# A change to a kernel

A Trainium2 kernel in raw Bass. Each change is traced through the code before it is run; then its result is given, and at the end why.

## The kernel

This version passes the check below. Parts that the changes do not touch are left out, as marked.

~~~python
import concourse.bass as bass
from concourse import mybir
from contextlib import ExitStack
import math
import numpy as np
P = 128
NS, NV, MU = 64, 96, 32
ROW = NS + NV
ROWA = ROW + 1
NW = 2 * NS + 2 * MU
EDGE_S = 8
OUTW = ROWA + MU
G = 4
SPARE = 8
RING = 48
X_RING = 48
GATHER_SEMS = 16
AHEAD = 60
TAIL = 10
HANDED = 2.0 ** -8
SLOTS = 4
CHUNK = 4
ROUNDS = 2
ZEROING = 3
BATCH = 7
LOADED = 3
STAGED = 4
Y_RING = 18
EPS = 1e-5
NEIGHBORS = 16.0
CONSTANTS = {
    "ident": (P, P), "weight": (P, 2 * P), "fc_w1": (2 * EDGE_S, 2 * NS), "fc_w2": (P, NW), "lin1_a": (P, ROW),
    "lin1_b": (NS, 2 * NS), "lin2_a": (P, NS + 1 + MU), "lin2_b": (P, OUTW), "sc_a": (P, ROW), "sc_b": (P, 2 * NS),
}
def batches_of(groups, first, last):
    sizes = first + [BATCH] * ((groups - sum(first) - sum(last)) // BATCH) + last
    starts = [sum(sizes[:b]) for b in range(len(sizes))]
    return list(zip(starts, sizes))
def wait(eng, sem, count):
    if count > 0:
        eng.wait_ge(sem, count)
def gnn_program(nc, xa, x_odd, x_last, src, dst, dst_rows, ea4, ea8t, constants, acc, out):
    fp32, i32 = mybir.dt.float32, mybir.dt.int32
    ALU, ACT = mybir.AluOpType, mybir.ActivationFunctionType
    NT = dst.shape[1]
    NPAIR = NT // 2
    NG = NT // G
    NODES = NT * P
    BATCHES = batches_of(NG, [2, BATCH - 2], [])
    NB = len(BATCHES)
    LOAD_OF = [(b, i) for b, (_, count) in enumerate(BATCHES) for i in range(count)]
    STATS = batches_of(NG, [], [4, BATCH - 4])
    NK = len(STATS)
    STAT_OF = [(k, i) for k, (_, count) in enumerate(STATS) for i in range(count)]
    TAIL_FIRST, TAIL_MIDDLE, TAIL_LAST = (STATS[NK - k][0] for k in (3, 2, 1))
    def after(k):
        g, count = STATS[k]
        return g + count
    def batch_rows(t, b):
        g, count = BATCHES[b]
        return t[g * G * P:(g + count) * G * P, :].rearrange("(p j) c -> p j c", p=P)
    def x_slot(pair):
        return (pair - NPAIR) % X_RING
    def group_rows(t, s):
        b, i = LOAD_OF[s]
        return batch_rows(t, b)[:, i * G:(i + 1) * G, :]
    ZEROS = acc.shape[0] // (SPARE * P)
    acc_z = acc.rearrange("(c p k) r -> c p (k r)", p=P, k=SPARE)
    with ExitStack() as ctx:
        def sb(name, shape, dt=fp32):
            return ctx.enter_context(nc.sbuf_tensor(name, shape, dt))
        def ps(name):
            return ctx.enter_context(nc.psum_tensor(name, [P, 512], fp32))
        def sem(name):
            return ctx.enter_context(nc.semaphore(name))
        constants_sb = sb("constants_sb", [P, constants.shape[1]])
        views, column = [], 0
        for rows, columns in CONSTANTS.values():
            views.append(constants_sb[0:rows, column:column + columns])
            column += columns
        ident_sb, weight_sb, fc_w1_sb, fc_w2_sb, lin1_a_sb, lin1_b_sb, lin2_a_sb, lin2_b_sb, sc_a_sb, sc_b_sb = views
        half_pi = sb("half_pi", [P, 1])
        back = sb("back", [P, 2])
        dst_f = sb("dst_f", [P, NT])
        spare_row = sb("spare_row", [P, NT], i32)
        to_spare = sb("to_spare", [P, NT])
        ea4_sb = sb("ea4_sb", [P, NT, 4])
        src_sb = sb("src_sb", [P, NT], i32)
        row_sb = sb("row_sb", [P, NT], i32)
        dst_i = row_sb
        is_last = sb("is_last", [P, NT])
        dstrow_sb = sb("dstrow_sb", [P, ROUNDS, 2 * CHUNK + 1, P], i32)
        CS_COLUMNS = LOADED * BATCH * G * ROWA
        shared = sb("shared", [P, CS_COLUMNS + Y_RING * G * ROW])
# ... lines 95 to 97 left out
        def edge(columns):
            nonlocal at
            at += columns
            return shared[:, at - columns:at]
        comb_sb = edge(RING * 2 * ROWA).rearrange("p (s j c) -> p s j c", s=RING, j=2)
        feat_sb = edge(SLOTS * 2 * OUTW).rearrange("p (s j c) -> p s j c", s=SLOTS, j=2)
# ... lines 104 to 106 left out
        q_sb = edge(SLOTS * 2 * 4).rearrange("p (s j c) -> p s j c", s=SLOTS, j=2)
        tm_sb = edge(2 * 3 * MU).rearrange("p (j d c) -> p j d c", j=2, d=3)
        ts_sb = edge(2 * MU).rearrange("p (j c) -> p j c", j=2)
        pa_sb = edge(2 * 2 * P).rearrange("p (s j c) -> p s j c", s=2, j=2)
# ... lines 111 to 115 left out
        shift_sb = edge(2 * 2).rearrange("p (s j) -> p s j", s=2)
        e8_sb = edge(ROUNDS * CHUNK * P)[0:2 * EDGE_S, :].rearrange("p (s k e) -> p s k e", s=ROUNDS, k=CHUNK)
        XL_COLUMNS = LOADED * BATCH * G * (ROW - P)
        x_shared = sb("x_shared", [P, XL_COLUMNS + LOADED * BATCH * G * ROWA])
# ... lines 120 to 123 left out
        xnt_sb = xnt_zeros[:, 0:2 * (G + 1) * P].rearrange("p (s c) -> p s c", s=2)
        zeros = xnt_zeros[:, 0:SPARE * ROWA]
        NJ = BATCH * G
        angles = sb("angles", [P, 3, NJ])
# ... lines 128 to 143 left out
        XTZ, FPT, OC, W = (ctx.enter_context(nc.psum_tensor(n, [P, 2, 512], fp32)) for n in ("XTZ", "FPT", "OC", "W"))
        XT, Z, F, PT, OUT, COMB = XTZ[:, 0, :], XTZ[:, 1, :], FPT[:, 0, :], FPT[:, 1, :], OC[:, 0, :], OC[:, 1, :]
# ... lines 146 to 152 left out
        weights_scaled = sem("weights_scaled")
        gathered = [sem(f"gathered{s}") for s in range(GATHER_SEMS)]
        src_in = sem("src_in")
        e8_in = [sem(f"e8_in{s}") for s in range(ROUNDS)]
        dstrow_in = [sem(f"dstrow_in{s}") for s in range(ROUNDS)]
        scattered = [sem(f"scattered{j}") for j in range(2)]
        xt_ready, z_ready, f_ready, w_ready = sem("xt_ready"), sem("z_ready"), sem("f_ready"), sem("w_ready")
        prodt_ready, out_ready, comb_ready = sem("prodt_ready"), sem("out_ready"), sem("comb_ready")
        h_done, xt_copied, f_copied, pt_copied = sem("h_done"), sem("xt_copied"), sem("f_copied"), sem("pt_copied")
        out_copied, comb_copied = sem("out_copied"), sem("comb_copied")
        q_done, prod_done, feat_done = sem("q_done"), sem("prod_done"), sem("feat_done")
        row_done = sem("row_done")
        tm_done, ts_done, vq_done, same_done, spare_done = (sem(n) for n in ("tm_done", "ts_done", "vq_done", "same_done", "spare_done"))
        last_done = sem("last_done")
        xn_in = [sem(f"xn_in{s}") for s in range(LOADED)]
# ... lines 168 to 180 left out
        def _(sp):
            sp.dma_start(src_sb[:, :], src).then_inc(src_in, 16)
            sp.dma_start(constants_sb[:, :], constants).then_inc(consts, 16)
            sp.wait_ge(zeroed_tile, 1)
            for c in range(ZEROS):
                wait(sp, acc_zeroed[c % ZEROING], c // ZEROING * 16)
                sp.dma_start(acc_z[c, :, :], zeros[:, :]).then_inc(acc_zeroed[c % ZEROING], 16)
            for z in range(ZEROING):
                sp.wait_ge(acc_zeroed[z], 16 * len(range(z, ZEROS, ZEROING)))
            def ring_free(columns):
                pairs = min(NPAIR, NPAIR - X_RING + -(-columns // (2 * ROWA)))
                sp.wait_ge(xt_ready, pairs)
                sp.wait_ge(q_done, pairs)
            def load_x_last(b):
                g, count = BATCHES[b]
                if b < LOADED:
                    ring_free((b + 1) * BATCH * G * (ROW - P))
                else:
                    over, groups = BATCHES[b - LOADED]
                    sp.wait_ge(xnt_ready, over + groups)
                sp.dma_start(xl_sb[:, b % LOADED, 0:count * P], batch_rows(x_last, b).rearrange("p j c -> p (j c)")
                             ).then_inc(xl_in[b % LOADED], 16)
            def load_x(b):
                g, count = BATCHES[b]
                if b < LOADED:
                    ring_free(XL_COLUMNS + (b * BATCH + count) * G * ROWA)
                else:
                    over, groups = BATCHES[b - LOADED]
                    sp.wait_ge(x_added, over + groups)
                    sp.wait_ge(xnt_ready, over + groups)
                    sp.wait_ge(triga_done, b - LOADED + 1)
                sp.dma_start(xn_sb[:, b % LOADED, 0:count * G, :], batch_rows(xa, b)).then_inc(xn_in[b % LOADED], 16)
            def load_acc(b):
                g, count = BATCHES[b]
                if b >= LOADED:
                    over, groups = BATCHES[b - LOADED]
                    sp.wait_ge(y_done, over + groups)
                sp.dma_start(cs_sb[:, b % LOADED, 0:count * G, :], batch_rows(acc, b)).then_inc(acc_in[b % LOADED], 16)
            def store(s):
                sp.wait_ge(norm_done, s + 1)
                if s >= TAIL_FIRST:
                    sp.wait_ge(norm_pool, s + 1 - TAIL_FIRST)
                if s >= TAIL_MIDDLE:
                    sp.wait_ge(norm_dve, s + 1 - TAIL_MIDDLE)
                sp.dma_start(group_rows(out, s), y_sb[:, s % Y_RING, :, :]).then_inc(stored[s % Y_RING], 16)
            for b in range(LOADED):
                load_x_last(b)
            load_x(0)
            load_x(1)
            for j in range(2):
                sp.wait_ge(scattered[j], 16 * NPAIR)
            load_acc(0)
            load_acc(1)
            load_x(2)
            load_acc(2)
            stores = 0
            for b in range(LOADED, NB):
                load_x(b)
                load_x_last(b)
                load_acc(b)
                g, count = BATCHES[b - 1]
                while stores < g - BATCH - 5:
                    store(stores)
                    stores += 1
            for s in range(stores, NG):
                if s != NG - 2:
                    store(s)
            for s in range(Y_RING):
                sp.wait_ge(stored[s], 16 * len(range(s, NG, Y_RING)))
        @block.gpsimd
        def _(pool):
            pool.memset(zeros[:, :], 0.0).then_inc(zeroed_tile, 1)
            pool.memset(half_pi[:, :], math.pi / 2).then_inc(prep, 1)
            pool.memset(back[:, :], 1.0 / HANDED).then_inc(prep, 1)
            pool.iota(spare_row[:, :], pattern=[[0, NPAIR], [P, 2]], base=NODES, channel_multiplier=1).then_inc(prep, 1)
            def gather(n):
                g, j = n // 2, n % 2
                sem_at, slot = g % GATHER_SEMS, x_slot(g)
                if j == 0:
                    if g >= X_RING:
                        pool.wait_ge(xt_ready, g - X_RING + 1)
                        pool.wait_ge(q_done, g - X_RING + 1)
                    if g >= GATHER_SEMS:
                        pool.wait_ge(gathered[sem_at], g // GATHER_SEMS * 32)
                pool.indirect_dma_start(
                    out=x_sb[:, slot, j * ROWA:(j + 1) * ROWA], out_offset=None, in_=(xa, x_odd)[j],
                    in_offset=bass.IndirectOffsetOnAxis(ap=src_sb[:, n:n + 1], axis=0),
                ).then_inc(gathered[sem_at], 16)
            def scatter(t):
                k, j = t // 2, t % 2
                if j == 0:
                    pool.wait_ge(row_done, k + 1)
                pool.wait_ge(comb_copied, t + 1)
                if k > 0:
                    pool.wait_ge(scattered[j], 16 * k)
                pool.indirect_dma_start(
                    out=acc, out_offset=bass.IndirectOffsetOnAxis(ap=row_sb[:, t:t + 1], axis=0),
                    in_=comb_sb[:, k % RING, j, :], in_offset=None, compute_op=ALU.add,
                ).then_inc(scattered[j], 16)
            pool.wait_ge(src_in, 16)
            for n in range(2 * AHEAD):
                gather(n)
            for z in range(ZEROING):
                pool.wait_ge(acc_zeroed[z], 16 * len(range(z, ZEROS, ZEROING)))
            left, over = NT - 2 * AHEAD, NT - 2 * TAIL
            for t in range(NT):
                scatter(t)
                if t < over:
                    for n in range(t * left // over, (t + 1) * left // over):
                        gather(2 * AHEAD + n)
            def multiply_angle(b):
                g, count = BATCHES[b]
                n, slot = count * G, b % LOADED
                pool.wait_ge(acc_in[slot], (b // LOADED + 1) * 16)
                pool.wait_ge(xn_in[slot], (b // LOADED + 1) * 16)
                if b:
                    pool.wait_ge(red_done, b)
                pool.tensor_tensor(out=angles[:, 0, 0:n], in0=cs_sb[:, slot, 0:n, ROW], in1=xn_sb[:, slot, 0:n, 0],
                                   op=ALU.mult).then_inc(multiplied, 1)
            def scale_trig(b):
                n = BATCHES[b][1] * G
                pool.wait_ge(trig_done, b + 1)
                if b >= 2:
                    over, groups = BATCHES[b - 2]
                    pool.wait_ge(y_done, over + groups)
                    pool.wait_ge(times_sine, over + groups)
                attr = xn_sb[:, b % LOADED, 0:n, 0]
                for h in range(2):
                    last = pool.tensor_tensor(out=trig_a[:, b % 2, h, 0:n], in0=trig[:, b % 2, h, 0:n], in1=attr, op=ALU.mult)
                last.then_inc(triga_done, 1)
            def conv_times_sine(g):
                b, i = LOAD_OF[g]
                rows = slice(i * G, (i + 1) * G)
                if i == 0:
                    pool.wait_ge(triga_done, b + 1)
                cs = cs_sb[:, b % LOADED, rows, 0:ROW]
                sine = trig_a[:, b % 2, 1, rows].rearrange("p (g o) -> p g o", o=1).to_broadcast([P, G, ROW])
                pool.tensor_tensor(out=cs, in0=cs, in1=sine, op=ALU.mult).then_inc(times_sine, 1)
            def add_x(g):
                b, i = LOAD_OF[g]
                rows = slice(i * G, (i + 1) * G)
                cs = cs_sb[:, b % LOADED, rows, 0:ROW]
                pool.wait_ge(times_sine, g + 1)
                pool.tensor_tensor(out=cs, in0=cs, in1=xn_sb[:, b % LOADED, rows, 1:ROWA], op=ALU.add).then_inc(x_added, 1)
            def normalize_tail(g):
                k, i = STAT_OF[g]
                pool.wait_ge(shift_done, k + 1)
                for j in (2, 3) if g < TAIL_MIDDLE else (2,) if g < TAIL_LAST else (1,):
                    n, y = i * G + j, y_sb[:, g % Y_RING, j, :]
                    last = pool.tensor_scalar(y, y, rstd_mean[:, k % STAGED, 0, n:n + 1], shift[:, k % STAGED, n:n + 1],
                                              ALU.mult, ALU.add)
                last.then_inc(norm_pool, 1)
# ... lines 333 to 348 left out
        def _(pe):
            pe.wait_ge(consts, 16)
            pe.wait_ge(weights_scaled, 1)
            def combine(t):
                e, j = t // 2, t % 2
                if j == 0:
                    pe.wait_ge(feat_done, e + 1)
                    pe.wait_ge(same_done, e + 1)
                wait(pe, comb_copied, t)
                out_rows = COMB[:, j * ROWA:(j + 1) * ROWA]
                last = nc.tensor.matmul(out_rows, same_sb[:, e % SLOTS, j, 0:P], feat_sb[:, e % SLOTS, j, 0:ROWA],
# ... lines 360 to 365 left out
            for k in range(-1, NPAIR + 4):
                e, d, c, a = k - 4, k - 2, k - 1, k + 1
                if 0 <= e < NPAIR:
                    combine(2 * e)
                if 0 <= d < NPAIR:
                    pe.wait_ge(pt_copied, d + 1)
                    wait(pe, out_copied, d)
                    for j in range(2):
                        o = j * OUTW
                        nc.tensor.matmul(OUT[:, o:o + OUTW], pt_sb[:, d % 2, (2 + j) * P:(3 + j) * P],
                                         lin2_b_sb[:, :], start=True, stop=False)
                        last = nc.tensor.matmul(OUT[:, o + NV:o + OUTW], pt_sb[:, d % 2, j * P:(j + 1) * P],
                                                lin2_a_sb[:, :], start=False, stop=True)
                    last.then_inc(out_ready, 1)
                if 0 <= e < NPAIR:
                    combine(2 * e + 1)
                if 0 <= c < NPAIR:
                    pe.wait_ge(prod_done, c + 1)
                    wait(pe, pt_copied, c)
                    for j in range(2):
                        nc.tensor.transpose(PT[:, j * P:(j + 1) * P], pa_sb[:, c % 2, j, :], ident_sb[:, :])
                    for j in range(2):
                        last = nc.tensor.transpose(PT[:, (2 + j) * P:(3 + j) * P], pb_sb[:, c % 2, j, :], ident_sb[:, :])
                    last.then_inc(prodt_ready, 1)
                if 0 <= k < NPAIR:
                    pe.wait_ge(xt_copied, k + 1)
                    wait(pe, f_copied, k)
                    for j in range(2):
                        nc.tensor.matmul(F[:, j * ROW:(j + 1) * ROW], xt_sb[:, k % 2, j * P:(j + 1) * P],
                                         lin1_a_sb[:, :], start=j == 0, stop=False)
                    last = nc.tensor.matmul(F[:, 0:2 * ROW].rearrange("p (j c) -> p j c", j=2)[:, :, 0:NS],
                                            xt_sb[0:NS, k % 2, 2 * P:3 * P],
                                            lin1_b_sb[:, :].rearrange("p (j c) -> p j c", j=2), start=False, stop=True)
                    last.then_inc(f_ready, 1)
                    pe.wait_ge(h_done, k + 1)
                    wait(pe, prod_done, k)
                    for j in range(2):
                        last = nc.tensor.matmul(W[:, j, 0:NW], h_sb[j * NS:(j + 1) * NS, k % 2, :],
                                                fc_w2_sb[j * NS:(j + 1) * NS, :], start=True, stop=True)
                    last.then_inc(w_ready, 1)
                if a < NPAIR:
                    chunk = a // CHUNK
                    pe.wait_ge(e8_in[chunk % ROUNDS], (chunk // ROUNDS + 1) * 16)
                    wait(pe, h_done, a)
                    nc.tensor.matmul(Z[:, 0:P], fc_w1_sb[:, :], e8_sb[:, chunk % ROUNDS, a % CHUNK, :],
                                     start=True, stop=True).then_inc(z_ready, 1)
                    pe.wait_ge(gathered[a % GATHER_SEMS], (a // GATHER_SEMS + 1) * 32)
                    wait(pe, xt_copied, a)
                    for b, column in enumerate((1, ROWA + ROW - P, 1 + P)):
                        last = nc.tensor.transpose(XT[:, b * P:(b + 1) * P], x_sb[:, x_slot(a), column:column + P],
                                                   ident_sb[:, :])
                    last.then_inc(xt_ready, 1)
            pe.wait_ge(xt_copied, NPAIR)
            pe.wait_ge(pt_copied, NPAIR)
            pe.wait_ge(prod_done, NPAIR)
            pe.wait_ge(comb_copied, NT)
            def transposes(g, b, i):
                if i == 0:
                    pe.wait_ge(xn_in[b % LOADED], (b // LOADED + 1) * 16)
                    pe.wait_ge(xl_in[b % LOADED], (b // LOADED + 1) * 16)
                if g >= 2:
                    pe.wait_ge(xnt_copied, g - 1)
                bank = xnt_banks[g % 2]
                for j in range(G):
                    nc.tensor.transpose(bank[:, 0, j * P:(j + 1) * P], xn_sb[:, b % LOADED, i * G + j, 1:1 + P], ident_sb[:, :])
                nc.tensor.transpose(bank[:, 1, 0:P], xl_sb[:, b % LOADED, i * P:(i + 1) * P], ident_sb[:, :]).then_inc(xnt_ready, 1)
            def self_connection(g):
                pe.wait_ge(xnt_copied, g + 1)
                if g >= 2:
                    pe.wait_ge(y_done, g - 1)
                banks, xnt = sc_banks[g % 2], xnt_sb[:, g % 2, :]
                for h in range(2):
# ... lines 438 to 455 left out
        def _(act):
            act.dma_start(dst_i[:, :], dst).then_inc(idx_in, 16)
            act.dma_start(ea4_sb[:, :, :], ea4).then_inc(idx_in, 16)
            def load_scalars(c):
                wait(act, z_ready, (c - ROUNDS + 1) * CHUNK)
                act.dma_start(e8_sb[:, c % ROUNDS, :, :], ea8t[c * CHUNK:(c + 1) * CHUNK, :, :].rearrange("k r e -> r k e")
                              ).then_inc(e8_in[c % ROUNDS], 16)
            def load_rows(c):
                wait(act, same_done, (c - ROUNDS + 1) * CHUNK)
                rows = dst_rows[2 * c * CHUNK:2 * (c + 1) * CHUNK + 1, :].rearrange("(o j) e -> o j e", o=1)
                act.dma_start(dstrow_sb[:, c % ROUNDS, :, :], rows.to_broadcast([P, 2 * CHUNK + 1, P])
                              ).then_inc(dstrow_in[c % ROUNDS], 16)
            def copy_combined(t):
                e, j = t // 2, t % 2
                act.wait_ge(comb_ready, t + 1)
                if j == 0:
                    act.wait_ge(last_done, e + 1)
                if e >= RING:
                    act.wait_ge(scattered[j], 16 * (e - RING + 1))
                nc.scalar.activation(comb_sb[:, e % RING, j, :], COMB[:, j * ROWA:(j + 1) * ROWA], ACT.Copy,
                                     scale=is_last[:, t:t + 1]).then_inc(comb_copied, 1)
            CHUNKS = NPAIR // CHUNK
            for c in range(ROUNDS):
                load_scalars(c)
                load_rows(c)
            for k in range(-1, NPAIR + 4):
                e, d, c, a = k - 4, k - 2, k - 1, k + 1
                if 0 <= e < NPAIR:
                    copy_combined(2 * e)
                if 0 <= d < NPAIR:
                    act.wait_ge(out_ready, d + 1)
                    wait(act, comb_ready, 2 * (d - SLOTS + 1))
                    nc.scalar.copy(feat_sb[:, d % SLOTS, :, :], OUT[:, 0:2 * OUTW].rearrange("p (j c) -> p j c", j=2)
                                   ).then_inc(out_copied, 1)
                if 0 <= e < NPAIR:
                    copy_combined(2 * e + 1)
                    if (e + 1) % CHUNK == 0 and (e + 1) // CHUNK + 1 < CHUNKS and (e + 1) // CHUNK + 1 >= ROUNDS:
                        load_rows((e + 1) // CHUNK + 1)
                if 0 <= c < NPAIR:
                    act.wait_ge(prodt_ready, c + 1)
                    wait(act, out_ready, c - 1)
                    nc.scalar.copy(pt_sb[:, c % 2, :], PT[:, :]).then_inc(pt_copied, 1)
                if 0 <= k < NPAIR:
                    act.wait_ge(f_ready, k + 1)
                    wait(act, prod_done, k - 1)
                    nc.scalar.copy(f_sb[:, k % 2, :, :], F[:, 0:2 * ROW].rearrange("p (j c) -> p j c", j=2)
                                   ).then_inc(f_copied, 1)
                if a < NPAIR:
                    act.wait_ge(z_ready, a + 1)
                    wait(act, w_ready, a - 1)
                    nc.scalar.activation(h_sb[:, a % 2, :], Z[:, 0:P], ACT.Silu, scale=1.0 / math.sqrt(8.0)
                                         ).then_inc(h_done, 1)
# ... lines 508 to 512 left out
            def copy_transposed(g):
                act.wait_ge(xnt_ready, g + 1)
                if g >= 2:
                    act.wait_ge(sc_ready, g - 1)
                nc.scalar.copy(xnt_sb[:, g % 2, :], xnt_banks[g % 2][:, :, :].rearrange("p h c -> p (h c)")[:, 0:(G + 1) * P]
                               ).then_inc(xnt_copied, 1)
            def sines(b):
                n = BATCHES[b][1] * G
                act.wait_ge(red_done, b + 1)
                if b >= 2:
                    act.wait_ge(triga_done, b - 1)
                nc.scalar.activation(redabs[:, 0:n], red[:, b % 2, 0:n], ACT.Abs).then_inc(abs_done, 1)
                nc.scalar.activation(trig[:, b % 2, 1, 0:n], red[:, b % 2, 0:n], ACT.Sin)
                act.wait_ge(abs_done, b + 1)
                nc.scalar.activation(trig[:, b % 2, 0, 0:n], redabs[:, 0:n], ACT.Sin,
                                     bias=half_pi[:, :], scale=-1.0).then_inc(trig_done, 1)
            def normalize(s):
                k, i = STAT_OF[s]
                act.wait_ge(shift_done, k + 1)
                y = y_sb[:, s % Y_RING, :, :]
                for j in range(G if s < TAIL_FIRST else 2 if s < TAIL_LAST else 1):
                    n = i * G + j
                    last = nc.scalar.activation(y[:, j, :], y[:, j, :], ACT.Identity, bias=shift[:, k % STAGED, n:n + 1],
                                                scale=rstd_mean[:, k % STAGED, 0, n:n + 1])
                last.then_inc(norm_done, 1)
# ... lines 538 to 541 left out
            for g in range(NG):
# ... lines 543 to 548 left out
                if normalized < ready:
                    normalize(normalized)
                    normalized += 1
                if i == min(4, BATCHES[b][1] - 2) and 1 <= b < NB - 1:
                    sines(b + 1)
            while normalized < NG:
# ... lines 555 to 562 left out
        def _(dve):
# ... lines 564 to 583 left out
            for k in range(NPAIR + 3):
                d = k - 3
                if d >= 0:
                    o = feat_sb[:, d % SLOTS, :, :]
                    dve.wait_ge(out_copied, d + 1)
                    nc.vector.tensor_tensor(
                        vq_sb[:, :, :, :],
                        o[:, :, ROWA:OUTW].rearrange("p j (c o) -> p j c o", o=1).to_broadcast([P, 2, MU, 3]),
                        q_sb[:, d % SLOTS, :, 1:4].rearrange("p j (o c) -> p j o c", o=1).to_broadcast([P, 2, MU, 3]),
                        ALU.mult).then_inc(vq_done, 1)
                    chunk = d // CHUNK
                    if d % CHUNK == 0:
                        dve.wait_ge(dstrow_in[chunk % ROUNDS], (chunk // ROUNDS + 1) * 16)
                    wait(dve, comb_ready, 2 * (d - SLOTS) + 3)
                    for j in range(2):
                        r = d % CHUNK * 2 + j
                        last = nc.vector.scalar_tensor_tensor(
                            same_sb[:, d % SLOTS, j, :], dstrow_sb[:, chunk % ROUNDS, r:r + 2, :].rearrange("p b e -> p (b e)"),
                            dst_f[:, 2 * d + j:2 * d + j + 1], weight_sb[:, :], ALU.is_equal, ALU.mult,
                            accum_out=later_cnt[:, d % 2, j:j + 1])
                    last.then_inc(same_done, 1)
                    dve.wait_ge(vq_done, d + 1)
                    nc.vector.tensor_tensor(o[:, :, 0:NV], o[:, :, 0:NV],
                                            vq_sb[:, :, :, :].rearrange("p j c o -> p j (c o)"),
                                            ALU.add).then_inc(feat_done, 1)
                if k < NPAIR:
                    dve.wait_ge(gathered[k % GATHER_SEMS], (k // GATHER_SEMS + 1) * 32)
                    nc.vector.tensor_tensor(q_sb[:, k % SLOTS, :, :], ea4_sb[:, 2 * k:2 * k + 2, :],
                                            x_sb[:, x_slot(k), 0:2 * ROWA:2 * ROWA - 1].rearrange(
                                                "p (j o) -> p j o", o=1).to_broadcast([P, 2, 4]),
                                            ALU.mult).then_inc(q_done, 1)
                if d >= 0:
                    dve.wait_ge(same_done, d + 1)
                    nc.vector.scalar_tensor_tensor(shift_sb[:, d % 2, :], later_cnt[:, d % 2, :], 1.0,
                                                   to_spare[:, 2 * d:2 * d + 2], ALU.is_gt, ALU.mult
                                                   ).then_inc(spare_done, 1)
                    nc.vector.scalar_tensor_tensor(is_last[:, 2 * d:2 * d + 2], later_cnt[:, d % 2, :], 2.0,
                                                   back[:, :], ALU.is_lt, ALU.mult).then_inc(last_done, 1)
                if k < NPAIR:
                    f, q = f_sb[:, k % 2, :, :], q_sb[:, k % SLOTS, :, :]
                    w = W[:, :, 0:NW]
                    dve.wait_ge(q_done, k + 1)
                    dve.wait_ge(f_copied, k + 1)
                    nc.vector.tensor_tensor(tm_sb[:, :, :, :], f[:, :, NS:ROW].rearrange("p j (d c) -> p j d c", d=3),
                                            q[:, :, 1:4].rearrange("p j (d o) -> p j d o", o=1).to_broadcast([P, 2, 3, MU]),
                                            ALU.mult).then_inc(tm_done, 1)
                if d >= 0:
                    dve.wait_ge(spare_done, d + 1)
                    nc.vector.tensor_tensor(row_sb[:, 2 * d:2 * d + 2], shift_sb[:, d % 2, :],
                                            dst_f[:, 2 * d:2 * d + 2], ALU.add).then_inc(row_done, 1)
                if k < NPAIR:
                    dve.wait_ge(w_ready, k + 1)
                    wait(dve, prodt_ready, k - 1)
                    for j in range(2):
                        nc.vector.scalar_tensor_tensor(pa_sb[:, k % 2, j, 0:NS], f[:, j, 0:NS], q[:, j, 0:1],
                                                       w[:, j, 0:NS], ALU.mult, ALU.mult)
                    dve.wait_ge(tm_done, k + 1)
                    nc.vector.tensor_reduce(ts_sb[:, :, :], tm_sb[:, :, :, :].rearrange("p j d c -> p j c d"),
                                            mybir.AxisListType.X, ALU.add).then_inc(ts_done, 1)
                    for j in range(2):
                        nc.vector.scalar_tensor_tensor(
                            pb_sb[:, k % 2, j, 0:NV].rearrange("p (d c) -> p d c", d=3),
                            f[:, j, NS:ROW].rearrange("p (d c) -> p d c", d=3), q[:, j, 0:1],
                            w[:, j, 2 * NS:2 * NS + MU].rearrange("p (o c) -> p o c", o=1).to_broadcast([P, 3, MU]),
                            ALU.mult, ALU.mult)
                    nc.vector.tensor_tensor(pa_sb[:, k % 2, :, NS:P], f[:, :, 0:NS], w[:, :, NS:2 * NS], ALU.mult)
                    dve.wait_ge(ts_done, k + 1)
                    nc.vector.tensor_tensor(pb_sb[:, k % 2, :, NV:P], ts_sb[:, :, :], w[:, :, 2 * NS + MU:NW],
                                            ALU.mult).then_inc(prod_done, 1)
            C1 = 6.28125
            C2 = 2.0 * math.pi - C1
            MAGIC = 1.5 * 2.0 ** 23
            PI = 3.1415925
            ANGLE_LINKS, MOMENT_LINKS = 4, 15
            X = mybir.AxisListType.X
            def by_group(t, count):
                return t[:, 0:count * G].rearrange("p (i j) -> p i j", j=G)
            def twice(t, count):
                return t.rearrange("p i (j o) -> p i j o", o=1).to_broadcast([P, count, G, 2])
            def angle(b):
                count = BATCHES[b][1]
# ... lines 665 to 680 left out
                if b >= 2:
                    dve.wait_ge(trig_done, b - 1)
                nc.vector.tensor_scalar(by_group(red[:, b % 2, :], count), rd, -PI, PI, ALU.max, ALU.min).then_inc(red_done, 1)
                yield
            def moments_of(k):
# ... lines 686 to 756 left out
            def mean_shift(k):
                n = STATS[k][1] * G
                dve.wait_ge(root_done, k + 1)
                dve.wait_ge(mean_done, k + 1)
                if k >= STAGED:
                    dve.wait_ge(norm_done, after(k - STAGED))
                nc.vector.tensor_reduce(shift[:, k % STAGED, 0:n], rstd_mean[:, k % STAGED, :, 0:n].rearrange("p r n -> p n r"),
                                        X, ALU.mult).then_inc(shift_done, 1)
# ... lines 765 to 779 left out
            def stats_tile(g, j):
                k, i = STAT_OF[g]
                if j == 0:
                    dve.wait_ge(y_done, g + 1)
                tile = nc.vector.bn_stats(stats[:, k % 2, i * G + j, 0:6], y_sb[:, g % Y_RING, j, :])
                if j == G - 1:
                    tile.then_inc(stats_done, 1)
            def normalize_tail(g, tiles):
                k, i = STAT_OF[g]
                dve.wait_ge(shift_done, k + 1)
                for j in tiles:
                    n = i * G + j
                    y = y_sb[:, g % Y_RING, j, :]
                    last = nc.vector.tensor_scalar(y, y, rstd_mean[:, k % STAGED, 0, n:n + 1], shift[:, k % STAGED, n:n + 1],
                                                   ALU.mult, ALU.add)
                last.then_inc(norm_dve, 1)
# ... lines 796 to 805 left out
                    if g == after(k) + 1:
                        behind = moments_of(k)
                for j in range(G):
                    if g < NG:
                        y_tile(g, j)
                    next(behind, None)
                for j in range(G):
                    if g:
                        stats_tile(g - 1, j)
                    next(behind, None)
                    next(ahead, None)
                for _ in ahead:
                    pass
                for k in range(NK - 2):
                    if g == after(k) + 3:
                        mean_shift(k)
            for _ in behind:
                pass
            mean_shift(NK - 2)
            for _ in moments_of(NK - 1):
                pass
            mean_shift(NK - 1)
            for g in range(TAIL_MIDDLE, NG):
                normalize_tail(g, (3,) if g < TAIL_LAST else (2, 3))
def layouts(x, src, dst, edge_attr_4, edge_attr_8, node_vec1, sc_w0, sc_w1, lin1_w0, lin1_w1, fc_w1,
            fc_w2, lin2_w0, lin2_w1, lin3_w, tiles):
    n, e = x.shape[0], src.shape[0]
    rows = tiles * P
    f32 = np.float32
    xa = np.zeros((rows, ROWA), f32)
    xa[:n, 0], xa[:n, 1:1 + NV], xa[:n, 1 + NV:] = node_vec1[:, 0], x[:, NS:], x[:, :NS]
    src_p = np.zeros(rows, np.int32)
    src_p[:e] = src
    dst_p = np.full(rows, n, np.int32)
    dst_p[:e] = dst
    ea4 = np.zeros((rows, 4), f32)
    ea4[:e] = edge_attr_4
    ea8 = np.zeros((rows, EDGE_S), f32)
    ea8[:e] = edge_attr_8
    def by_component(w, rows_grouped, cols_grouped):
        u, c = w.shape
        m = np.zeros((u, 3, c, 3), f32)
        for d in range(3):
            m[:, d, :, d] = w
        if rows_grouped:
            m = m.transpose(1, 0, 2, 3).reshape(3 * u, c, 3)
        else:
            m = m.reshape(3 * u, c, 3)
        if cols_grouped:
            m = m.transpose(0, 2, 1)
        return np.ascontiguousarray(m.reshape(3 * u, 3 * c))
    lin2_a = np.zeros((P, NS + 1 + MU), f32)
    lin2_a[:NS, :NS] = lin2_w0[:NS]
    lin2_a[:NS, NS] = lin3_w[:NS, 0]
    lin2_a[NS:, NS + 1:] = lin2_w1[:NS]
    lin2_b = np.zeros((P, OUTW), f32)
    lin2_b[:NV, :NV] = by_component(lin2_w1[NS:], True, False)
    lin2_b[NV:, NV:ROW] = lin2_w0[NS:]
    lin2_b[NV:, ROW] = lin3_w[NS:, 0]
    sc_a = np.zeros((P, ROW), f32)
    sc_a[:NV, :NV] = by_component(sc_w1, False, False)
    sc_a[NV:, NV:] = sc_w0[:P - NV]
    lin1_a = np.zeros((P, ROW), f32)
    lin1_a[:NV, NS:] = by_component(lin1_w1, False, True)
    lin1_a[NV:, :NS] = lin1_w0[:P - NV]
    def two_tiles(w):
        m = np.zeros((2 * w.shape[0], 2 * w.shape[1]), f32)
        m[:w.shape[0], :w.shape[1]] = m[w.shape[0]:, w.shape[1]:] = w
        return m
    order = np.arange(P)
    values = {
        "fc_w1": two_tiles(fc_w1),
        "fc_w2": np.concatenate([fc_w2, fc_w2]),
        "lin1_a": lin1_a,
        "lin1_b": two_tiles(lin1_w0[P - NV:]),
        "lin2_a": lin2_a,
        "lin2_b": lin2_b,
        "sc_a": sc_a,
        "sc_b": np.concatenate([two_tiles(sc_w0[P - NV:])] * 2),
        "ident": np.eye(P, dtype=f32),
        "weight": np.concatenate([np.triu(np.ones((P, P))), np.full((P, P), HANDED)], axis=1).astype(f32),
    }
    constants = np.concatenate([np.pad(values[name], ((0, P - shape[0]), (0, 0)))
                                for name, shape in CONSTANTS.items()], axis=1)
    return {
        "xa": xa,
        "x_odd": np.concatenate([xa[:, 1 + P:], xa[:, 1:1 + P], xa[:, :1]], axis=1),
        "x_last": np.ascontiguousarray(xa[:, 1 + P:]),
        "src": src_p.reshape(P, tiles),
        "dst": dst_p.reshape(P, tiles),
        "dst_rows": np.concatenate([dst_p.reshape(P, tiles).T, np.full((1, P), -1, np.int32)]),
        "ea4": ea4.reshape(P, tiles, 4),
        "ea8t": np.ascontiguousarray(ea8.reshape(P, tiles // 2, 2, EDGE_S).transpose(1, 2, 3, 0)
                                     ).reshape(tiles // 2, 2 * EDGE_S, P),
        "constants": constants,
    }
def kernel(x, src, dst, edge_attr_4, edge_attr_8, node_vec1, L0_gnn_sc_w0, L0_gnn_sc_w1, L0_gnn_lin1_w0,
           L0_gnn_lin1_w1, L0_gnn_fc_w1, L0_gnn_fc_w2, L0_gnn_lin2_w0, L0_gnn_lin2_w1, L0_gnn_lin3_w):
    import concourse.bacc as bacc
    from concourse.bass_utils import run_bass_kernel_spmd
    n = x.shape[0]
    tiles = -(-max(n + 1, src.shape[0]) // (P * 2 * G)) * 2 * G
    arrays = layouts(*(np.asarray(a) for a in (
        x, src, dst, edge_attr_4, edge_attr_8, node_vec1, L0_gnn_sc_w0, L0_gnn_sc_w1, L0_gnn_lin1_w0,
        L0_gnn_lin1_w1, L0_gnn_fc_w1, L0_gnn_fc_w2, L0_gnn_lin2_w0, L0_gnn_lin2_w1, L0_gnn_lin3_w)), tiles)
    nc = bacc.Bacc("TRN2", target_bir_lowering=False, num_devices=1)
    args = {k: nc.dram_tensor(k, a.shape, mybir.dt.from_np(a.dtype), kind="ExternalInput").ap()
            for k, a in arrays.items()}
    args["acc"] = nc.dram_tensor("acc", [(tiles + SPARE) * P, ROWA], mybir.dt.float32, kind="Internal").ap()
    args["out"] = nc.dram_tensor("out", [tiles * P, ROW], mybir.dt.float32, kind="ExternalOutput").ap()
    gnn_program(nc, **args)
    r = run_bass_kernel_spmd(nc, [arrays], core_ids=[0])
    got = r.results[0]["out"][:n]
    return np.concatenate([got[:, NV:], got[:, :NV]], axis=1)
~~~

## The check

Each version is built for the chip and then run in the instruction-level simulator with its race detector on. The run must end, and the outputs must be finite and agree with the reference within bounds. A version can fail by a data race, a semaphore race, a deadlock, NaN or inf, wrong values, a read of memory that it has not written, or a refusal by the build. The simulator fills memory that was never written with NaN and refuses most reads of bytes that still belong to an earlier tile.

## Change 1, to the kernel above

~~~diff
--- before.py
+++ after.py
@@ -39,7 +39,7 @@
 def wait(eng, sem, count):
     if count > 0:
         eng.wait_ge(sem, count)
-def gnn_program(nc, xa, x_odd, x_last, src, dst, dst_rows, ea4, ea8t, constants, acc, out):
+def gnn_program(nc, edge_tiles, xa, x_odd, x_last, src, dst, dst_rows, ea4, ea8t, constants, acc, out):
     fp32, i32 = mybir.dt.float32, mybir.dt.int32
     ALU, ACT = mybir.AluOpType, mybir.ActivationFunctionType
     NT = dst.shape[1]
@@ -64,6 +64,9 @@
     def group_rows(t, s):
         b, i = LOAD_OF[s]
         return batch_rows(t, b)[:, i * G:(i + 1) * G, :]
+    def wait_gathered(eng, pair):
+        tiles = len(range(2 * pair, min(2 * pair + 2, edge_tiles)))
+        eng.wait_ge(gathered[pair % GATHER_SEMS], pair // GATHER_SEMS * 32 + tiles * 16)
     ZEROS = acc.shape[0] // (SPARE * P)
     acc_z = acc.rearrange("(c p k) r -> c p (k r)", p=P, k=SPARE)
     with ExitStack() as ctx:
@@ -228,7 +231,7 @@
             load_x(0)
             load_x(1)
             for j in range(2):
-                sp.wait_ge(scattered[j], 16 * NPAIR)
+                sp.wait_ge(scattered[j], 16 * len(range(j, edge_tiles, 2)))
             load_acc(0)
             load_acc(1)
             load_x(2)
@@ -282,12 +285,13 @@
                 gather(n)
             for z in range(ZEROING):
                 pool.wait_ge(acc_zeroed[z], 16 * len(range(z, ZEROS, ZEROING)))
-            left, over = NT - 2 * AHEAD, NT - 2 * TAIL
-            for t in range(NT):
-                scatter(t)
+            left, over = edge_tiles - 2 * AHEAD, NT - 2 * TAIL
+            for t in range(0, NT, 2):
                 if t < over:
-                    for n in range(t * left // over, (t + 1) * left // over):
+                    for n in range(t * left // over, (t + 2) * left // over):
                         gather(2 * AHEAD + n)
+                for u in range(t, min(t + 2, edge_tiles)):
+                    scatter(u)
             def multiply_angle(b):
                 g, count = BATCHES[b]
                 n, slot = count * G, b % LOADED
@@ -409,7 +413,7 @@
                     wait(pe, h_done, a)
                     nc.tensor.matmul(Z[:, 0:P], fc_w1_sb[:, :], e8_sb[:, chunk % ROUNDS, a % CHUNK, :],
                                      start=True, stop=True).then_inc(z_ready, 1)
-                    pe.wait_ge(gathered[a % GATHER_SEMS], (a // GATHER_SEMS + 1) * 32)
+                    wait_gathered(pe, a)
                     wait(pe, xt_copied, a)
                     for b, column in enumerate((1, ROWA + ROW - P, 1 + P)):
                         last = nc.tensor.transpose(XT[:, b * P:(b + 1) * P], x_sb[:, x_slot(a), column:column + P],
@@ -607,7 +611,7 @@
                                             vq_sb[:, :, :, :].rearrange("p j c o -> p j (c o)"),
                                             ALU.add).then_inc(feat_done, 1)
                 if k < NPAIR:
-                    dve.wait_ge(gathered[k % GATHER_SEMS], (k // GATHER_SEMS + 1) * 32)
+                    wait_gathered(dve, k)
                     nc.vector.tensor_tensor(q_sb[:, k % SLOTS, :, :], ea4_sb[:, 2 * k:2 * k + 2, :],
                                             x_sb[:, x_slot(k), 0:2 * ROWA:2 * ROWA - 1].rearrange(
                                                 "p (j o) -> p j o", o=1).to_broadcast([P, 2, 4]),
@@ -828,20 +832,20 @@
             for g in range(TAIL_MIDDLE, NG):
                 normalize_tail(g, (3,) if g < TAIL_LAST else (2, 3))
 def layouts(x, src, dst, edge_attr_4, edge_attr_8, node_vec1, sc_w0, sc_w1, lin1_w0, lin1_w1, fc_w1,
-            fc_w2, lin2_w0, lin2_w1, lin3_w, tiles):
+            fc_w2, lin2_w0, lin2_w1, lin3_w, tiles, edge_tiles):
     n, e = x.shape[0], src.shape[0]
     rows = tiles * P
     f32 = np.float32
     xa = np.zeros((rows, ROWA), f32)
     xa[:n, 0], xa[:n, 1:1 + NV], xa[:n, 1 + NV:] = node_vec1[:, 0], x[:, NS:], x[:, :NS]
-    src_p = np.zeros(rows, np.int32)
-    src_p[:e] = src
-    dst_p = np.full(rows, n, np.int32)
-    dst_p[:e] = dst
-    ea4 = np.zeros((rows, 4), f32)
-    ea4[:e] = edge_attr_4
-    ea8 = np.zeros((rows, EDGE_S), f32)
-    ea8[:e] = edge_attr_8
+    def by_tile(values, fill):
+        padded = np.full((P * edge_tiles,) + values.shape[1:], fill, values.dtype)
+        padded[:e] = values
+        whole = np.full((P, tiles) + values.shape[1:], fill, values.dtype)
+        whole[:, :edge_tiles] = padded.reshape((P, edge_tiles) + values.shape[1:])
+        return whole
+    src_p, dst_p = by_tile(src.astype(np.int32), 0), by_tile(dst.astype(np.int32), n)
+    ea4, ea8 = by_tile(edge_attr_4, 0), by_tile(edge_attr_8, 0)
     def by_component(w, rows_grouped, cols_grouped):
         u, c = w.shape
         m = np.zeros((u, 3, c, 3), f32)
@@ -891,10 +895,10 @@
         "xa": xa,
         "x_odd": np.concatenate([xa[:, 1 + P:], xa[:, 1:1 + P], xa[:, :1]], axis=1),
         "x_last": np.ascontiguousarray(xa[:, 1 + P:]),
-        "src": src_p.reshape(P, tiles),
-        "dst": dst_p.reshape(P, tiles),
-        "dst_rows": np.concatenate([dst_p.reshape(P, tiles).T, np.full((1, P), -1, np.int32)]),
-        "ea4": ea4.reshape(P, tiles, 4),
+        "src": src_p,
+        "dst": dst_p,
+        "dst_rows": np.concatenate([dst_p.T, np.full((1, P), -1, np.int32)]),
+        "ea4": ea4,
         "ea8t": np.ascontiguousarray(ea8.reshape(P, tiles // 2, 2, EDGE_S).transpose(1, 2, 3, 0)
                                      ).reshape(tiles // 2, 2 * EDGE_S, P),
         "constants": constants,
@@ -905,15 +909,16 @@
     from concourse.bass_utils import run_bass_kernel_spmd
     n = x.shape[0]
     tiles = -(-max(n + 1, src.shape[0]) // (P * 2 * G)) * 2 * G
+    edge_tiles = -(-src.shape[0] // P)
     arrays = layouts(*(np.asarray(a) for a in (
         x, src, dst, edge_attr_4, edge_attr_8, node_vec1, L0_gnn_sc_w0, L0_gnn_sc_w1, L0_gnn_lin1_w0,
-        L0_gnn_lin1_w1, L0_gnn_fc_w1, L0_gnn_fc_w2, L0_gnn_lin2_w0, L0_gnn_lin2_w1, L0_gnn_lin3_w)), tiles)
+        L0_gnn_lin1_w1, L0_gnn_fc_w1, L0_gnn_fc_w2, L0_gnn_lin2_w0, L0_gnn_lin2_w1, L0_gnn_lin3_w)), tiles, edge_tiles)
     nc = bacc.Bacc("TRN2", target_bir_lowering=False, num_devices=1)
     args = {k: nc.dram_tensor(k, a.shape, mybir.dt.from_np(a.dtype), kind="ExternalInput").ap()
             for k, a in arrays.items()}
     args["acc"] = nc.dram_tensor("acc", [(tiles + SPARE) * P, ROWA], mybir.dt.float32, kind="Internal").ap()
     args["out"] = nc.dram_tensor("out", [tiles * P, ROW], mybir.dt.float32, kind="ExternalOutput").ap()
-    gnn_program(nc, **args)
+    gnn_program(nc, edge_tiles, **args)
     r = run_bass_kernel_spmd(nc, [arrays], core_ids=[0])
     got = r.results[0]["out"][:n]
     return np.concatenate([got[:, NV:], got[:, :NV]], axis=1)
~~~

### Trace

1. Hunks in order.
   - `gnn_program` gains the parameter `edge_tiles`.
   - `wait_gathered` is new. It waits on `gathered[pair % 16]` for `pair // 16 * 32 + tiles * 16`.
   - SP's wait before `load_acc(0)` drops from `16 * NPAIR` to `16 * len(range(j, edge_tiles, 2))` on `scattered[j]`.
   - The pool loop steps by pairs, gathers before it scatters, and gathers and scatters only tiles below `edge_tiles`.
   - PE and DVE use `wait_gathered` for `x_sb`.
   - `layouts` pads by tile through `by_tile`. `kernel` computes `edge_tiles = ceil(e / P)` and passes it on.

2. Sizes. `LOAD_OF` and `STAT_OF` must cover all NG groups in batches of 7, so NG is a multiple of 7. NT is a multiple of 8, so NT is a multiple of 56. `left = edge_tiles - 2 * AHEAD` points to NT above 120, for example NT=168, NPAIR=84. `tiles` comes from `max(n + 1, e)` rounded up to 1024, while `edge_tiles` rounds e up to 128. The new code has an effect only where `edge_tiles < NT`. Take 165 as a worked value: tiles 165, 166 and 167 are absent, that is, half of pair 82 and all of pair 83.

3. Layout. Edge i goes to partition `i // edge_tiles`, tile `i % edge_tiles`. `by_tile` gives shapes (P, tiles, ...), so `src`, `dst`, `ea4`, `ea8` and `dst_p.T` keep the shapes the program expects. Fill is 0, or n for `dst`. A real edge in tile 164 has dst < n and cannot match the n-filled tile 165, so no real sum is handed to a tile that is never scattered. Padded edges may be handed on, but they carry zeros for row n, outside `[:n]`.

4. Can the gather waits hang? Pair 82 has `tiles` = 1: 82 // 16 = 5, so the wait is for 176, and the semaphore of index 2 gets five full pairs (160) plus 16. Pair 83 waits for 160, met by pairs 3, 19, 35, 51 and 67. The wait would fail only if pair p-16 were itself short, which takes more than 16 missing pairs or so. With e setting `tiles`, at most 7 tiles are missing. If n sets it, the size of e is not printed, so that remains conditional.

5. What do absent tiles read? `x_slot(83)` is 47, and 47 was last gathered for pair 35, so finite data is there. Pair 82 has j=0 new and j=1 left from pair 34. The wait on the same semaphore index (48 is a multiple of 16) covers those older gathers. `ea4` and `ea8` are zero, so `q_sb` and `W` are zero, and the products and features for these tiles are zero. No unwritten bytes are read.

6. Does gathering before scattering block the pool queue? With NT=168, left=45 and over=148. At t=0 the range is 0 to 90 // 148 = 0, so no gather. At t=74 it is 22 to 23, tile 142, pair 71, which waits `xt_ready` and `q_done` for 24. Pairs 0 to 36 have already been scattered, so these are far behind. At t=146 the range ends at 45, tile 164. The ranges join without gap. `copy_combined` is held by scatters only from pair 48 on, so the first gathers need no scatter. `scatter(t)` needs transposes about five pairs ahead, already gathered. This closes.

7. Other waits on `scattered`: `copy_combined` wants at most 16 * (84 - 48) = 576, and 82 scatters on j=1 give 1312. `scatter` asks for 16 * k of its own j, all issued before. SP's new counts are 83 * 16 = 1328 for j=0 and 82 * 16 = 1312 for j=1, exactly the increments issued. The counts themselves are reachable.

8. What did the old SP wait also order? Scatter of tile 167 waits `comb_copied >= 168`, so `scattered` at 16 * NPAIR told SP that every ACT write to `comb_sb` was over. The new count tells it only that tile 164 was scattered, thus `comb_copied >= 165`. ACT still executes `copy_combined(165)`, `(166)` and `(167)`, each writing `comb_sb[:, e % RING, j, :]`. Do these bytes meet those that SP loads next?

9. `shared` has CS_COLUMNS = 3 * 28 * 161 = 13524 plus 18 * 640 = 11520, so 25044 columns. `comb_sb` is the first printed `edge(...)`, 48 * 322 = 15456 columns. The other printed edge views, `feat_sb` 1544, `q_sb` 32, `tm_sb` 192, `ts_sb` 64, `pa_sb` 512, `shift_sb` 4 and `e8_sb` 1024, add 3372, with more in the omitted lines. The definitions of `cs_sb` and the starting `at` are in omitted lines 95 to 97. The name CS_COLUMNS and the total show `cs_sb` in this tensor, and the sizes leave no room for `comb_sb` beside all of it. With both starting at 0, slot 2 of `cs_sb` is columns 9016 to 13523, which are comb slots 28 to 41.

10. Pairs 82 and 83 have comb slots 34 and 35: columns 10948 to 11591. `load_acc(2)` has 7 groups and fills 9016 to 13523, so it overwrites exactly these. With NPAIR=112, the last pairs use slots 14 and 15, in `load_acc(1)`'s columns 4508 to 7727, so another size can meet the same hazard.

11. Does another SP wait close it? Before `load_acc(2)`, `load_x(2)` calls `ring_free(2688 + 21 * 644 = 16212)`, 51 slots, capped to NPAIR: `xt_ready >= 84` and `q_done >= 84`. PE raises the last `xt_ready` at k=82, while `combine` of pair 83 comes at k=87. DVE raises the last `q_done` at k=83, and `feat_done` for pair 83 comes at k=86. Neither wait implies the last `comb_copied`. `scattered` implies only 165 copies. SP waits on `comb_copied` nowhere in the printed lines.

12. PE's later `pe.wait_ge(comb_copied, NT)` orders PE's own tail, not SP's DMA. So the DMA write into `cs_sb` and the ACT writes to `comb_sb` from absent tiles have no order. The Trainium skill states that engines run independent streams and synchronize only through semaphores. A scatter's completion takes microseconds, so ACT may often be done in time, but that is no order.

13. Weighing. Layout, gather counts and pool order hold for a few missing tiles. A deadlock needs many missing pairs, which nothing printed establishes. The unordered pair, `load_acc` against `copy_combined` of unscattered tiles, follows whenever `edge_tiles < NT` and those slots fall within the columns of `cs_sb` that `load_acc(0)`, `load_acc(1)` and `load_acc(2)` fill. A data race is the likeliest first failure. The remaining doubt is the unseen sizes and omitted lines.

Verdict before the run: it fails with a data race (chance of passing: 17 in 100).

### Result

The version failed with a data race.

~~~text
RaceCondition: Single-core race (core 0)
WRITE(shared) without proper synchronization with prior op READ(shared) which is PE instruction #4115, but this WRITE is only synchronized with PE instructions through #4113. The current op is SDMA packets on HWDGE queue of SP (qSPDynamicHW) engines 0,1,2,3,4,5,6,7,8,9,10,11,12,13,14,15 (#57 on engine 0).
Prior Instruction I-12034 :  PE Matmult out=[dt.float32@OC_set+673:[[1024, 128], [1, 161]]] in=[dt.float32@shared_set+966:[[25044, 128], [1, 161]], dt.float32@shared_set+22856:[[25044, 128], [1, 128]]] start_tensor_calc=False stop_tensor_calc=True tile_size=(128, 128) tile_position=(0, 0)  update:S[comb_ready]++1
Current Instruction I-172 :  SP DMACopy wait:S[scattered1]>=3120 out=[dt.float32@shared_set:[[25044, 128], [1, 1288]]] in=[dt.float32@acc_set:[[1288, 128], [1, 1288]]] queue=qSPDynamicHW mode=Copy oob_is_err=True cce_op=AluOpType.bypass single_packet=False ant_dge_precooked=True  update:S[acc_in0]+=16
~~~

## Trying a fix

Steps 8 and 11 found it: `load_acc(0)` waits `scattered[1]` only to 3120. Its write of columns 0 to 1287 meets PE's read at 966, likely from `combine`'s left-out lines; slot 3 begins there. SP must wait `comb_copied >= NT`, which covers unscattered tiles' PE reads and ACT writes at every `load_acc`.

~~~diff
--- before.py
+++ after.py
@@ -233,4 +233,5 @@
             for j in range(2):
                 sp.wait_ge(scattered[j], 16 * len(range(j, edge_tiles, 2)))
+            sp.wait_ge(comb_copied, NT)
             load_acc(0)
             load_acc(1)
~~~

ACT raises `comb_copied` to NT only after `comb_ready` reached NT, so the last PE reads and ACT writes of `comb_sb` precede all three first loads. The scatter waits still guard DMA reads. The count is reachable: `copy_combined` runs for every tile and needs no later SP load. A second race in left-out lines, or a count that absent tiles break elsewhere, remains the main risk, and a small one. Chance of passing: 87 in 100.

The patched version passed the check.

The pass confirms that a wait for the copies of the tiles that are never scattered closes the reported race, and no second fault showed; the patched version was not run on a chip. It cures the fault. The overlap of `load_acc(0)` with the last absent tiles' `combine` and copy, which it takes away, was the race itself; the SP loads behind it now wait as well. The line of PE's read is left out, but the message bears out that it belongs to `combine`: its output at column 673 of `OC`, 161 columns wide, is 512 + `ROWA`, the `out_rows` of an odd tile, and it raises `comb_ready`.

## Why change 1 failed

The rule that decides the case comes from the Trainium skill's overview: engines order only through semaphores. Before the change each tile was scattered, and `scatter(t)` first waits `comb_copied` for `t + 1`, so the full `scattered` counts also told SP that PE and ACT were done with `comb_sb`.

A chip could be harmed: the PE result of an absent tile is never scattered, but its late `copy_combined` could write inside the accumulator rows just loaded.

The trace in hindsight. Step 8 decided it: the lowered `scattered` count no longer covers `comb_sb` work of absent tiles, and step 11 found no other wait that does. One sentence of step 2 is false: the new code also has an effect where `edge_tiles` equals NT, since the pool loop then still gathers before it scatters, as step 1 says; this had no part in the fault. The trace paired `load_acc` with the ACT write; the message names a PE read, left unordered by the same lowered wait. Step 9 supposed that `cs_sb` and `comb_sb` both start at column 0; the destination at offset 0 and the operand at a multiple of 322 agree with this. Its worked size of NT=168 met `load_acc(2)`; the run met `load_acc(0)`, and step 10 had noted that another size can meet the same hazard elsewhere. The conditional hang of step 4 has the same waits in the patched version and did not occur there.

To carry over. When a change skips the last scatters and lowers the wait that counted them, list every engine's access to the shared bytes which that wait ordered, those of the skipped tiles included, and check that some remaining wait covers each before the bytes are reused.
